# A change to a kernel

A Trainium2 kernel in Tile for eight cores. Each change is traced through the code before it is run; then its result is given, and at the end why.

## The inputs

From the reference program:

~~~python
kernel_name = 'mk_vit_tower_d1_tok_img768_r4_1c338b'
~~~

The reference program's inputs, by name, type and shape, before any split over the cores:

~~~text
x: bfloat16 [32, 3, 96, 96]
L0_tok_ln1_w: bfloat16 [768]
L0_tok_ln1_b: bfloat16 [768]
L0_tok_W: bfloat16 [768, 192]
L0_tok_b: bfloat16 [192]
L0_tok_ln2_w: bfloat16 [192]
L0_tok_ln2_b: bfloat16 [192]
L0_tok_cls: bfloat16 [1, 192]
L0_tok_pos: bfloat16 [37, 192]
L0_attn_A_re: bfloat16 [192, 64]
L0_attn_A_im: bfloat16 [192, 64]
L0_attn_B_mat: bfloat16 [192, 64]
L0_attn_C_mat: bfloat16 [192, 64]
L0_attn_delta: bfloat16 [192]
L0_ffn_gate_weight: bfloat16 [16, 192]
L0_ffn_Wg: bfloat16 [16, 768, 192]
L0_ffn_Wu: bfloat16 [16, 768, 192]
L0_ffn_Wd: bfloat16 [16, 192, 768]
L0_ffn_Ws_g: bfloat16 [384, 192]
L0_ffn_Ws_u: bfloat16 [384, 192]
L0_ffn_Ws_d: bfloat16 [192, 384]
~~~

## The kernel

This version passes the check below. Parts that the changes do not touch are left out, as marked.

~~~python
import ml_dtypes
import numpy as np
from concourse import bass, mybir
BF = mybir.dt.bfloat16
FP = mybir.dt.float32
ALU = mybir.AluOpType
AF = mybir.ActivationFunctionType
ALL = [list(range(8))]
P = 128
D = 192
H = 96
ROWS = 74
TOK = 148
NT = 8 * TOK
CAP = 148
NF = 37
# ... lines 17 to 30 left out
class Packed:
    def __init__(self):
        self.parts, self.at, self.n = [], {}, 0
    def add(self, name, a):
        a = np.asarray(a, np.float32)
        rows = a.shape[0]
        flat = a.reshape(rows, -1)
        full = np.zeros((P, flat.shape[1]), np.float32)
        full[:rows] = flat
        if full.shape[1] % 2:
            full = np.concatenate([full, np.zeros((P, 1), np.float32)], 1)
        self.at[name] = (rows, self.n, flat.shape[1])
        self.parts.append(full)
        self.n += full.shape[1]
    def array(self, dtype):
        return np.ascontiguousarray(np.concatenate(self.parts, 1).astype(dtype))
def build_constants():
    early, dft, late, fp, pick = Packed(), Packed(), Packed(), Packed(), Packed()
# ... lines 49 to 72 left out
    ex = np.arange(P) // 64
# ... lines 74 to 85 left out
    slot = np.full((P, 3), -7.0)
# ... lines 87 to 90 left out
    fp.add("slot", slot)
    late.add("sel", (np.arange(156)[None, :] == first[:, None] + 8).astype(np.float32))
    selc = np.zeros((32, TOK))
    for p in range(32):
        selc[p, NF * (p % 4)] = 1
    late.add("selc", selc)
    hs = np.zeros((ROWS, 2, TOK))
# ... lines 98 to 105 stand in the diff
    fp.add("reset", np.tile(reset.reshape(1, -1), (P, 1)))
    fp.add("thr0", (-1 + rep * step[0])[:, None])
    for k in range(2):
        fp.add("c%d" % k, (rep * step[k + 1] - step[k] - rep * step[k])[:, None])
    return early, dft, late, fp, pick, step
EARLY, DFT, LATE, FPC, PICK, STEP = build_constants()
def kernel(tc, ins, outs):
    nc = tc.nc
    ET = mybir.EngineType
    ins = {k: v[tuple(slice(None) for _ in v.shape)] for k, v in ins.items()}
    out = outs[0][:, :, :]
    V, S, G, T, SP = nc.vector, nc.scalar, nc.gpsimd, nc.tensor, nc.sync
    early_d = nc.inline_tensor(EARLY.array(ml_dtypes.bfloat16), name="c_early")
# ... lines 119 to 129 stand in the diff
            return sb.tile(shape, dt, name=name)
        def const(tile, packed, name):
# ... lines 132 to 139 stand in the diff
        names = ["L0_attn_A_re", "L0_attn_A_im", "L0_attn_B_mat", "L0_attn_C_mat"]
        dl = st("dl", [12, 2], BF)
        W = st("W", [P, 2, 3, D], BF)
        wb = st("wb", [P, 2, 2, 3], BF)
        cf = st("cf", [P, FPC.n], FP)
        b0 = st("b0", [1, D], BF)
        SP.dma_start(out=dl[:], in_=ins["L0_attn_delta"].rearrange("(i a) -> i a", a=2))
        for k in (1, 0):
            SP.dma_start(out=abcd[:, k, :], in_=ins[names[k]].rearrange("(i a) n -> i (a n)", a=2))
        SP.dma_start(out=W[:].rearrange("p h c d -> p h (c d)"), in_=ins["L0_tok_W"].rearrange("(h p c) d -> p h (c d)", h=2, c=3))
        SP.dma_start(out=cf[:], in_=fp_d[:, :])
        SP.dma_start(out=wb[:, 0], in_=ins["L0_tok_ln1_w"].rearrange("(h p c) -> p h c", h=2, c=3))
        for k in (2, 3):
            SP.dma_start(out=abcd[:, k, :], in_=ins[names[k]].rearrange("(i a) n -> i (a n)", a=2))
        G.dma_start(out=wb[:, 1], in_=ins["L0_tok_ln1_b"].rearrange("(h p c) -> p h c", h=2, c=3))
        G.dma_start(out=b0[:], in_=ins["L0_tok_b"].unsqueeze(0))
        w2 = st("w2", [ROWS, D], BF)
        G.dma_start(out=w2[:], in_=ins["L0_tok_ln2_w"].unsqueeze(0).broadcast_to([ROWS, D]))
# ... lines 158 to 162 left out
        G.dma_start(out=pos[:], in_=ins["L0_tok_pos"].unsqueeze(0).broadcast_to([2, NF, D]))
        Wsg = st("Wsg", [P, 3, D], BF)
        Wsu = st("Wsu", [P, 3, D], BF)
        Wsd = st("Wsd", [96, 2, 384], BF)
        Wg = st("Wg", [P, 2, 6, D], BF)
        Wu = st("Wu", [P, 2, 6, D], BF)
        Wd = st("Wd", [96, 2, 2, 768], BF)
        cd = st("cd", [P, DFT.n], BF)
        SP.dma_start(out=cd[:], in_=dft_d[:, :])
        gw = st("gw", [16, D], BF)
        SP.dma_start(out=gw[:], in_=ins["L0_ffn_gate_weight"])
        SP.dma_start(out=Wg[:].rearrange("p e i d -> p e (i d)"), in_=ins["L0_ffn_Wg"].rearrange("e (p i) d -> p e (i d)", i=6))
        SP.dma_start(out=Wu[:].rearrange("p e i d -> p e (i d)"), in_=ins["L0_ffn_Wu"].rearrange("e (p i) d -> p e (i d)", i=6))
# ... lines 176 to 182 stand in the diff
        SP.dma_start(out=Wsd[:], in_=ins["L0_ffn_Ws_d"].rearrange("(h p) f -> p h f", h=2))
        ident = const(ce, EARLY, "ident")
        half = const(ce, EARLY, "half")
        fwd = const(cd, DFT, "fwd").rearrange("p (e f) -> p e f", e=2)
        inv = const(cd, DFT, "inv").rearrange("p (e r) -> p e r", e=2)
        fk3 = const(cd, DFT, "fk3").rearrange("p (i f) -> p i f", i=3)
# ... lines 189 to 197 stand in the diff
        V.memset(epsc[:, 0:1], EPS)
        V.memset(epsc[:, 1:2], EPS * EPS)
# ... lines 200 to 203 left out
        V.memset(e32[:, 32:33], 1.0)
        zrow = st("zrow", [1, 2 * D], BF)
        V.memset(zrow[:], 0.0)
        x2 = st("x2", [ROWS, 2, XW], BF)
        G.memset(x2[:, :, D:D + 2], 0.0)
        pfil = pfp.tile([P, 512], FP, name="pfil")
        def warm(n, cols=512):
            for _ in range(n):
                T.matmul(pfil[:, 0:cols], lhsT=onesb, rhs=wsrc[:, 0:cols], start=True, stop=True)
        WgT = st("WgT", [96, 2, 2, 6, P], BF)
        WuT = st("WuT", [96, 2, 2, 6, P], BF)
        WdT = st("WdT", [P, 2, 6, D], BF)
        WsgT = st("WsgT", [96, 2, 3, P], BF)
        WsuT = st("WsuT", [96, 2, 3, P], BF)
        WsdT = st("WsdT", [P, 3, D], BF)
# ... lines 219 to 232 stand in the diff
                    src, dst = (Wg, WgT) if which == "g" else (Wu, WuT)
                    for i in range(6):
                        T.transpose(out=pt[0:96, i * P:(i + 1) * P], in_=src[:, e, i, h * 96:(h + 1) * 96], identity=ident)
                    copy(dst[:, h, e], pt[0:96, 0:768].rearrange("p (i f) -> p i f", i=6))
                else:
                    for ii in range(3):
                        for hh in range(2):
                            T.transpose(out=pt[:, ii * D + hh * 96:ii * D + hh * 96 + 96], in_=Wd[:, e, hh, 3 * h + ii::6], identity=ident[0:96, 0:96])
                    copy(WdT[:, e, 3 * h:3 * h + 3, :], pt[:, 0:576].rearrange("p (i d) -> p i d", i=3))
            def flip_shared(src, dst, nm, copy):
                pt = ps("pt" + nm, BF)
                if nm == "sd":
                    for i in range(3):
                        for h in range(2):
                            T.transpose(out=pt[:, i * D + h * 96:i * D + h * 96 + 96], in_=Wsd[:, h, i::3], identity=ident[0:96, 0:96])
                    copy(WsdT[:], pt[:, 0:576].rearrange("p (i d) -> p i d", i=3))
                else:
                    for h in range(2):
                        for i in range(3):
# ... lines 252 to 284 stand in the diff
            ang = st("ang", [P, 2, 12, 13])
            angk = st("angk", [P, 2, 12, 13])
# ... lines 287 to 293 stand in the diff
            V.scalar_tensor_tensor(dA[:, 1], prm[:, 1, :], float(1 / (2 * np.pi)), prm[:, 4, :], ALU.mult, ALU.mult)
            V.tensor_tensor(dA[:, 0], prm[:, 0, :], prm[:, 4, :], ALU.mult)
            V.tensor_copy(w1f[:], wb[:, 0].rearrange("p h c -> p (h c)"))
            V.tensor_tensor(ang[:, 0], dA[:, 1, :].unsqueeze(2).broadcast_to([P, 12, 13]), mb, ALU.mult)
            G.tensor_tensor(argr[:], dA[:, 0, :].unsqueeze(2).broadcast_to([P, 12, 13]), mb, ALU.mult)
            scale_w(0)
            V.tensor_scalar(ang[:, 1], ang[:, 0], 0.25, None, ALU.add)
            scale_w(1)
# ... lines 302 to 319 stand in the diff
            lnv = st("lnv", [1, TOK])
            V.tensor_scalar(negmu[:], pr1[0:1, 0:TOK], -1.0 / 768, None, ALU.mult)
            V.tensor_copy(wbl[:, :, 0], wb[:, 0].rearrange("p h c -> p (h c)"))
            V.tensor_tensor(musq[:], negmu[:], negmu[:], ALU.mult)
            V.tensor_copy(wbl[:, :, 32], wb[:, 1].rearrange("p h c -> p (h c)"))
# ... lines 325 to 347 stand in the diff
            for j in range(2):
                T.matmul(pe[0:ROWS, j:j + 1], lhsT=varr[:, j * ROWS:(j + 1) * ROWS], rhs=epsc[0:1, 0:1], start=True, stop=True)
            for j in range(2):
                js = slice(j * ROWS, (j + 1) * ROWS)
                T.matmul(py[j][0:ROWS, 0:D], lhsT=rows[:, 1, js], rhs=csb[:, 1, :], start=False, stop=True)
            pcol = st("pcol", [ROWS, 2])
            S.activation(pcol[:], pe[0:ROWS, 0:2], AF.Identity, bias=epsc[0:ROWS, 1:2])
# ... lines 355 to 375 left out
            V.tensor_tensor(t[8], t[8], t[9], ALU.subtract)
# ... lines 377 to 379 left out
            V.tensor_tensor(ca[:], za, t[6].unsqueeze(1).unsqueeze(3).broadcast_to([P, 2, 12, 7]), ALU.mult)
            V.tensor_tensor(cb[:], za, t[8].unsqueeze(1).unsqueeze(3).broadcast_to([P, 2, 12, 7]), ALU.mult)
# ... lines 382 to 393 stand in the diff
                for k in range(2):
# ... lines 395 to 399 left out
            with tc.collective(replica_groups=ALL, shared_outs=[kall[:]], sems=1, stream="k") as cc:
# ... lines 401 to 410 stand in the diff
                S.activation(lnb[:, n, j:j + 1], mv[:, 1:2], AF.Ln, bias=bias)
                S.activation(rs[:], lnb[:, n, j:j + 1], AF.Exp, scale=-0.5)
# ... lines 413 to 435 stand in the diff
            kf = st("kf", [111, D], BF)
            S.copy(kf[:].rearrange("p (g i a) -> p i g a", i=3, a=2), pkf[0:111, 0:D].rearrange("p (i g a) -> p i g a", i=3, a=2))
            pu = [ps("pu0"), ps("pu1")]
            for j in range(2):
# ... lines 440 to 458 stand in the diff
            for j in range(2):
                V.tensor_scalar(x2[:, j, 0:D], h1[:, j], mv4[j][:, 0:1], rs4[j][:], ALU.subtract, ALU.mult)
            xt = st("xt", [96, 2, 2, ROWS], BF)
            pxt = ps("pxt", BF)
            for j in range(2):
                for h in range(2):
                    o = (h * 2 + j) * ROWS
                    T.transpose(out=pxt[0:96, o:o + ROWS], in_=x2[:, j, h * 96:(h + 1) * 96], identity=ident[0:ROWS, 0:ROWS])
            V.tensor_copy(xt[:], pxt[0:96, 0:4 * ROWS].rearrange("p (h j r) -> p h j r", h=2, j=2))
# ... lines 468 to 487 stand in the diff
                cc.wait_inc(cc.sems[0], inc, acquire=[x2_all])
            for k in range(2):
# ... lines 490 to 535 stand in the diff
                        qk = st("qk%d" % k, [P, 1])
                        G.tensor_tensor(qk[:], thr, const(cf, FPC, "c%d" % k), ALU.add)
                        nx = st("thr%d" % (k + 1), [P, 1])
                        V.scalar_tensor_tensor(nx[:], pn[:, k:k + 1], STEP[k], qk[:], ALU.mult, ALU.add)
                        thr = nx[:]
# ... lines 541 to 562 stand in the diff
                base = -1.0 - STEP[0] - STEP[1]
                V.scalar_tensor_tensor(mk[:, 0], tot, base, sT[:], ALU.add, ALU.is_lt)
                V.scalar_tensor_tensor(ge[:], tot, base - STEP[2], sT[:], ALU.add, ALU.is_le)
                V.tensor_tensor(mk[:, 1], ge[:], mk[:, 0], ALU.subtract)
                scn = st("scn", [P, 4, 10], BF)
                V.tensor_tensor_scan(scn[:].rearrange("p s i -> p (s i)"), const(cf, FPC, "reset"), mk[:].rearrange("p k e i -> p (k e i)"), 0.0, ALU.mult, ALU.add)
                T.matmul(pn[:, 16:20], lhsT=tri, rhs=scn[:, :, 9], start=True, stop=False)
                T.matmul(pn[:, 18:20], lhsT=onesb, rhs=scn[:, 0:2, 9], start=False, stop=True)
                pf_ = st("pfx", [P, 4, 10])
                V.tensor_tensor(pf_[:], scn[:], pn[:, 16:20].unsqueeze(2).broadcast_to([P, 4, 10]), ALU.add)
# ... lines 573 to 609 stand in the diff
                T.transpose(out=pqt[0:20, 0:P], in_=qb[:], identity=ident)
                qt = st("qt", [20, P], BF)
                S.copy(qt[:], pqt[0:20, 0:P])
                SP.dma_start(out=q_d, in_=qt[:])
                qrow = st("qrow", [P, 3, 1280], BF)
                SP.dma_start(out=qrow[:, 0:2, :].rearrange("p e n -> p (e n)"), in_=q_d.rearrange("a p -> (a p)").unsqueeze(0).broadcast_to([P, 2560]))
                SP.dma_start(out=qrow[0:64, 2, :], in_=q_d.rearrange("(e i) p -> e (i p)", e=2).unsqueeze(1).broadcast_to([2, 32, 1280]))
                act = st("act", [P, 2, 6, 160], BF)
                orow = st("orow", [P, 3, D], BF)
# ... lines 619 to 634 stand in the diff
                        T.matmul(po[:, 0:D], lhsT=act[:, e, i, main[e]], rhs=WdT[:, e, i, :], start=i == 0, stop=i == 5)
                    S.mul(orow[:, e, :], po[:, 0:D], sgc[:, e:e + 1])
                    tl = slice(32 * e, 32 * e + 32)
                    for i in range(6):
                        T.matmul(poc[tl, 32:32 + D], lhsT=act[:, e, i, tail[e]], rhs=WdT[:, e, i, :], start=i == 0, stop=i == 5)
                    V.tensor_scalar(orow[tl, 2, :], poc[tl, 32:32 + D], sgc[tl, 2:3], None, ALU.mult)
# ... lines 641 to 647 stand in the diff
                        V.tensor_scalar(oh[0:n, i, e, :], (iota, iota2)[e][0:n], qq[0:n, e, i:i + 1], None, ALU.is_equal)
                        for h in range(2):
# ... lines 650 to 689 stand in the diff
                for gi, grp in enumerate(groups):
                    n9 = min(len(grp), 9 - grp[0])
                    yps.append(st("yp%d" % gi, [P, n9, D], BF))
                    rvs.append(st("rv%d" % gi, [P, n9, D], BF))
                with tc.collective(replica_groups=ALL, shared_outs=[r[:] for r in rvs] + [rc[:]], sems=4, stream="y") as cc:
                    incs = []
                    for gi, grp in enumerate(groups):
                        yp = yps[gi]
                        for a in range(0, len(grp), 2):
                            pt = ps("pyo%d" % grp[a])
# ... lines 700 to 707 left out
                            else:
                                S.copy(yp[:, 0, :], pt[:, 0:D])
                                V.tensor_copy(yc[:], pt[0:32, D:2 * D])
                        incs.append(cc.remote_dma_broadcast_einops(rvs[gi][:].rearrange("p i d -> p (i d)"), yp[:].rearrange("p i d -> p (i d)"),
                                                                   remote_sem=cc.sems[gi], rearrange="R (S p) f -> S (R p) f"))
                    incs.append(cc.remote_dma_broadcast_einops(rc[:], yc[:], remote_sem=cc.sems[3], rearrange="R (S p) f -> S (R p) f"))
                    for gi in range(4):
# ... lines 715 to 735 stand in the diff
                SP.dma_start(out=out.rearrange("b t d -> (b t d)").rearrange("(r p f) -> p r f", r=8, f=2 * D), in_=fall[:])
~~~

## The check

Each version is built for the chip and then run in the instruction-level simulator with its race detector on. The run must end, and the outputs must be finite and agree with the reference within bounds. A version can fail by a data race, a semaphore race, a deadlock, NaN or inf, wrong values, a read of memory that it has not written, or a refusal by the build. The simulator fills memory that was never written with NaN and refuses most reads of bytes that still belong to an earlier tile. Tile gives a tile its slot at its first write; tiles of one tag take their slots in the order in which the code first writes them, while other ready work may be reordered; a deadlock over slots is found when the kernel is built. The race detector takes semaphore waits and drains, with what follows from them, as order. Queue order serves between TensorE's matmuls and transposes, except in the row-tile case below; on another engine it does not order a compute instruction's write after an earlier compute instruction's read, whatever the distance. It also counts as data races, when nothing orders them, two engines on one PSUM bank and 32-partition quadrant, reads included; two matmuls from different row tiles of one tiling mode into one bank and quadrant; and two Pool instructions in which different Q7 cores both read or both write the same 16 partitions, the cores being counted from each operand's start partition. A wait on an engine's compute instruction covers its earlier compute instructions. Most reads of SBUF or PSUM bytes last written under another tensor's name are refused, padding included.

## Change 1, to the kernel above

~~~diff
--- before.py
+++ after.py
@@ -98,8 +98,9 @@
     for j in range(2):
         hs[np.arange(ROWS), j, j * ROWS + np.arange(ROWS)] = 1
     late.add("hs", hs)
-    pick.add("erow", np.stack([ex == 0, ex == 1]))
+    pick.add("erow", np.stack([ex == 0, ex == 0, ex == 1, ex == 1]))
     mult = np.concatenate([np.arange(6), 6 * np.arange(7)])
+    fp.add("odd", -(np.arange(32) % 2.0)[:, None])
     fp.add("mult", np.tile(mult, (P, 1)))
     reset = np.ones((4, 10))
     reset[:, 0] = 0
@@ -119,11 +120,11 @@
     dft_d = nc.inline_tensor(DFT.array(ml_dtypes.bfloat16), name="c_dft")
     late_d = nc.inline_tensor(LATE.array(ml_dtypes.bfloat16), name="c_late")
     fp_d = nc.inline_tensor(FPC.array(np.float32), name="c_fp")
-    pick_d = nc.inline_tensor(PICK.array(ml_dtypes.bfloat16)[0:2], name="c_pick")
+    pick_d = nc.inline_tensor(PICK.array(ml_dtypes.bfloat16)[0:4], name="c_pick")
     XW = D + 2 + 32
     x2_all = nc.dram_tensor("x2_all", [8, 2, ROWS, XW], BF)[:, :, :, :]
     q_d = nc.dram_tensor("q_d", [20, P], BF)[:, :]
-    pid = V.partition_id()
+    gpid = G.partition_id()
     with tc.sbuf_pool(name="sb", bufs=1) as sb, tc.psum_pool(name="pfill", bufs=1) as pfp, \
             tc.manual_schedule(engines={ET.PE, ET.Activation, ET.DVE, ET.SP, ET.Pool}):
         def st(name, shape, dt=FP):
@@ -132,8 +133,9 @@
             rows, at, n = packed.at[name]
             return tile[0:rows, at:at + n]
         S.preload_act_table_set("silu_and_others")
-        X = st("X", [72, 16, 6, 16], BF)
-        SP.dma_start(out=X[:].rearrange("p a b c -> p (a b c)"), in_=ins["x"].rearrange("b c (nh ph) w -> (b c nh) (ph w)", ph=16))
+        X = [st("X%d" % j, [36, 16, 6, 16], BF) for j in range(2)]
+        for j in range(2):
+            SP.dma_start(out=X[j][:].rearrange("p a b c -> p (a b c)"), in_=ins["x"][2 * j:2 * j + 2].rearrange("b c (nh ph) w -> (b c nh) (ph w)", ph=16))
         ce = st("ce", [P, EARLY.n], BF)
         SP.dma_start(out=ce[:], in_=early_d[:, :])
         abcd = st("abcd", [12, 4, P], BF)
@@ -176,7 +178,7 @@
         SP.dma_start(out=Wsu[:], in_=ins["L0_ffn_Ws_u"].rearrange("(p i) d -> p i d", i=3))
         SP.dma_start(out=Wsg[:], in_=ins["L0_ffn_Ws_g"].rearrange("(p i) d -> p i d", i=3))
         cl = st("cl", [P, LATE.n], BF)
-        cp = st("cp", [2, PICK.n], BF)
+        cp = st("cp", [4, PICK.n], BF)
         SP.dma_start(out=cl[:], in_=late_d[:, :])
         SP.dma_start(out=cp[:], in_=pick_d[:, :])
         SP.dma_start(out=Wd[:].rearrange("p e h f -> p (e h) f"), in_=ins["L0_ffn_Wd"].rearrange("e (h p) f -> p (e h) f", h=2))
@@ -189,9 +191,10 @@
         wsrc = st("wsrc", [P, 512], BF)
         V.memset(wsrc[:], 1.0)
         onesb = wsrc[:, 0:P]
-        XT = [st("XT%d" % c, [P, TOK, 2], BF) for c in range(3)]
-        for c in range(3):
-            V.memset(XT[c][:, 0:TOK:NF, :], 0.0)
+        XT = [[st("XT%d%d" % (j, c), [P, ROWS, 2], BF) for c in range(3)] for j in range(2)]
+        for j in range(2):
+            for c in range(3):
+                V.memset(XT[j][c][:, 0:ROWS:NF, :], 0.0)
         rows = st("rows", [1, 2, TOK], BF)
         V.memset(rows[:], 0.0)
         epsc = st("epsc", [P, 2])
@@ -219,14 +222,14 @@
         ash = st("ash", [P, 3, TOK], BF)
         h1 = st("h1", [ROWS, 2, D])
         h1s = st("h1s", [ROWS, 2, 2, D], BF)
-        sent = st("sent", [16, 2, TOK], BF)
-        recv = st("recv", [2, 8, 2, TOK], BF)
+        sent = st("sent", [32, TOK], BF)
+        recv = st("recv", [4, 8, TOK], BF)
         xall = st("xall", [P, 9, XW], BF)
         xcls = st("xcls", [32, XW], BF)
         x2f = x2_all.rearrange("r j (e t) f -> (r j e) t f", e=2)
+        def ps(name, dt=FP):
+            return pp.tile([P, 512 if dt == FP else 1024], dt, name=name, tag="ps")
         with tc.psum_pool(name="p1", bufs=7) as pp:
-            def ps(name, dt=FP):
-                return pp.tile([P, 512 if dt == FP else 1024], dt, name=name, tag="ps")
             def flip_weight(which, e, h, copy):
                 pt = ps("pt%s%d%d" % (which, e, h), BF)
                 if which in "gu":
@@ -252,33 +255,39 @@
                             T.transpose(out=pt[0:96, (h * 3 + i) * P:(h * 3 + i + 1) * P], in_=src[:, i, h * 96:(h + 1) * 96], identity=ident)
                     copy(dst[:], pt[0:96, 0:768].rearrange("p (h i f) -> p h i f", h=2, i=3))
             warm(6)
-            XR = st("XR", [72, 6, 16, 16], BF)
-            V.tensor_copy(XR[:], X[:].rearrange("p ph nw pw -> p nw ph pw"))
-            XRf = XR[:].rearrange("p nw ph pw -> p (nw ph pw)")
-            pxt0 = ps("pxt0", BF)
-            for s in range(12):
-                T.transpose(out=pxt0[:, s * 72:(s + 1) * 72], in_=XRf[:, s * P:(s + 1) * P], identity=ident[0:72, 0:72])
-            pv = pxt0[:, 0:864].rearrange("p (s b c n) -> p c b n s", s=12, b=4, c=3)
-            def spread(c):
-                return XT[c][:].rearrange("p (b t) h -> p b (t h)", b=4)[:, :, 2:74].rearrange("p b (n s) -> p b n s", n=6)
-            V.tensor_copy(spread(0), pv[:, 0])
-            S.copy(spread(1), pv[:, 1])
-            V.tensor_copy(spread(2), pv[:, 2])
+            pxt0, XR = [], []
+            for j in range(2):
+                XR.append(st("XR%d" % j, [36, 6, 16, 16], BF))
+                V.tensor_copy(XR[j][:], X[j][:].rearrange("p ph nw pw -> p nw ph pw"))
+            for j in range(2):
+                pxt0.append(ps("pxt0%d" % j, BF))
+                XRf = XR[j][:].rearrange("p nw ph pw -> p (nw ph pw)")
+                for s in range(12):
+                    T.transpose(out=pxt0[j][:, s * 36:(s + 1) * 36], in_=XRf[:, s * P:(s + 1) * P], identity=ident[0:36, 0:36])
+            def spread(copy, j, c):
+                pv = pxt0[j][:, 0:432].rearrange("p (s b c n) -> p c b n s", s=12, b=2, c=3)
+                copy(XT[j][c][:].rearrange("p (b t) h -> p b (t h)", b=2)[:, :, 2:74].rearrange("p b (n s) -> p b n s", n=6), pv[:, c])
+            dlb = st("dlb", [12, 2, 64], BF)
+            V.tensor_copy(dlb[:], dl[:].unsqueeze(2).broadcast_to([12, 2, 64]))
+            for c in range(3):
+                spread(V.tensor_copy, 0, c)
             tp = ps("tpABC", BF)
             pd = ps("pdel")
-            dlb = st("dlb", [12, 2, 64], BF)
-            G.tensor_copy(dlb[:], dl[:].unsqueeze(2).broadcast_to([12, 2, 64]))
             prm = st("prm", [P, 5, 12])
             for k in (1, 0):
                 T.transpose(out=tp[:, k * 12:(k + 1) * 12], in_=abcd[:, k, :], identity=ident[0:12, 0:12])
             T.matmul(pd[:, 0:12], lhsT=dlb[:].rearrange("p a n -> p (a n)"), rhs=ident[0:12, 0:12], start=True, stop=True)
             S.copy(prm[:, 0:2, :], tp[:, 0:24].rearrange("p (k i) -> p k i", k=2))
             S.copy(prm[:, 4, :], pd[:, 0:12])
+            for c in range(3):
+                spread(S.copy, 1, c)
+            warm(2)
             for k in (2, 3):
                 T.transpose(out=tp[:, k * 12:(k + 1) * 12], in_=abcd[:, k, :], identity=ident[0:12, 0:12])
             pr1, pr2, pcb, pe = ps("pr1"), ps("pr2"), ps("pcb"), ps("pe")
-            for k in range(6):
-                T.matmul(pr1[0:1, 0:TOK], lhsT=onesb[:, 0:1], rhs=XT[k % 3][:, :, k // 3], start=k == 0, stop=k == 5)
+            for j in range(2):
+                for k in range(6):
+                    T.matmul(pr1[0:1, j * ROWS:(j + 1) * ROWS], lhsT=onesb[:, 0:1], rhs=XT[j][k % 3][:, :, k // 3], start=k == 0, stop=k == 5)
             mult = const(cf, FPC, "mult")
             dA = st("dA", [P, 2, 12])
             argr = st("argr", [P, 12, 13])
@@ -287,7 +296,7 @@
             w1f = st("w1f", [P, 6])
             Wp = st("Wp", [P, 6, D], BF)
             Wv = W[:].rearrange("p h c d -> p (h c) d")
-            X2 = [st("X2%d" % c, [P, TOK, 2], BF) for c in range(3)]
+            X2 = [[st("X2%d%d" % (j, c), [P, ROWS, 2], BF) for c in range(3)] for j in range(2)]
             def scale_w(k):
                 V.tensor_scalar(Wp[:, k, :], Wv[:, k, :], w1f[:, k:k + 1], None, ALU.mult)
             mb = mult.unsqueeze(1).broadcast_to([P, 12, 13])
@@ -302,18 +311,19 @@
             V.tensor_scalar(angk[:], ang[:], 12582912.0, 12582912.0, ALU.add, ALU.subtract)
             scale_w(2)
             V.tensor_tensor(ang[:], ang[:], angk[:], ALU.subtract)
+            S.copy(prm[:, 2:4, :], tp[:, 24:48].rearrange("p (k i) -> p k i", k=2))
             for k in (4, 5):
                 S.mul(Wp[:, k, :], Wv[:, k, :], w1f[:, k:k + 1])
-            S.activation(X2[1][:], XT[1][:], AF.Square)
+            for c in range(3):
+                S.activation(X2[1][c][:], XT[1][c][:], AF.Square)
             sc_ = st("sincos", [P, 2, 12, 13])
             S.activation(sc_[:], ang[:], AF.Sin, scale=6.283185)
             S.preload_act_table_set("natural_log_exp_and_others")
             mag = st("mag", [P, 12, 13])
             S.activation(mag[:], argr[:], AF.Exp)
-            S.copy(prm[:, 2:4, :], tp[:, 24:48].rearrange("p (k i) -> p k i", k=2))
             scale_w(3)
-            for c in (0, 2):
-                V.tensor_tensor(X2[c][:], XT[c][:], XT[c][:], ALU.mult)
+            for c in range(3):
+                V.tensor_tensor(X2[0][c][:], XT[0][c][:], XT[0][c][:], ALU.mult)
             negmu = st("negmu", [1, TOK])
             musq = st("musq", [1, TOK])
             varr = st("varr", [1, TOK])
@@ -325,23 +335,23 @@
             V.tensor_copy(rows[:, 0], negmu[:])
             py = [ps("py0"), ps("py1")]
             def embed(j):
-                js = slice(j * ROWS, (j + 1) * ROWS)
                 for k in range(6):
-                    T.matmul(py[j][0:ROWS, 0:D], lhsT=XT[k % 3][:, js, k // 3], rhs=Wp[:, k, :], start=k == 0, stop=False)
-            for k in (1, 4, 0, 3, 2, 5):
-                T.matmul(pr2[0:1, 0:TOK], lhsT=onesb[:, 0:1], rhs=X2[k % 3][:, :, k // 3], start=k == 1, stop=k == 5)
+                    T.matmul(py[j][0:ROWS, 0:D], lhsT=XT[j][k % 3][:, :, k // 3], rhs=Wp[:, k, :], start=k == 0, stop=False)
             embed(0)
+            for j in range(2):
+                for k in range(6):
+                    T.matmul(pr2[0:1, j * ROWS:(j + 1) * ROWS], lhsT=onesb[:, 0:1], rhs=X2[j][k % 3][:, :, k // 3], start=k == 0, stop=k == 5)
             for k in range(6):
                 T.matmul(pcb[0:33, 0:D], lhsT=wbl[:, k, :], rhs=Wv[:, k, :], start=k == 0, stop=False)
             T.matmul(pcb[0:33, 0:D], lhsT=e32[:], rhs=b0[:], start=False, stop=True)
             embed(1)
             csb = st("csb", [1, 2, D], BF)
-            S.copy(csb[:, 0, :], pcb[0:1, 0:D])
-            S.copy(csb[:, 1, :], pcb[32:33, 0:D])
             V.scalar_tensor_tensor(varr[:], pr2[0:1, 0:TOK], 1.0 / 768, musq[:], ALU.mult, ALU.subtract)
             S.activation(lnv[:], varr[:], AF.Ln, bias=epsc[0:1, 0:1])
             rv4 = rows[:, 1].rearrange("p (b t) -> p b t", b=4)[:, :, 1:NF]
             S.activation(rv4, lnv[:].rearrange("p (b t) -> p b t", b=4)[:, :, 1:NF], AF.Exp, scale=0.5)
+            S.copy(csb[:, 0, :], pcb[0:1, 0:D])
+            S.copy(csb[:, 1, :], pcb[32:33, 0:D])
             for j in range(2):
                 js = slice(j * ROWS, (j + 1) * ROWS)
                 T.matmul(py[j][0:ROWS, 0:D], lhsT=rows[:, 0, js], rhs=csb[:, 0, :], start=False, stop=False)
@@ -382,12 +392,15 @@
             ap = st("ap", [P, 2, 12, 7])
             V.tensor_tensor(ap[:, 0], ca[:, 0], cb[:, 1], ALU.add)
             V.tensor_tensor(ap[:, 1], ca[:, 1], cb[:, 0], ALU.subtract)
+            flip_weight("g", 0, 0, S.copy)
+            flip_weight("g", 0, 1, S.copy)
+            flip_weight("u", 0, 0, S.copy)
             tt = [st("tt1", [P, 12, 7, 6], BF), st("tt2", [P, 12, 7, 6], BF)]
             def outer(eng, k):
                 s = 1 - k
                 eng.tensor_tensor(tt[k][:], ap[:, s].unsqueeze(3).broadcast_to([P, 12, 7, 6]),
                                   zz[:, s, :, 0:6].unsqueeze(2).broadcast_to([P, 12, 7, 6]), ALU.mult)
-            outer(V, 1)
+            outer(G, 1)
             outer(V, 0)
             pk = ps("pk")
             for g in range(4):
@@ -401,10 +414,13 @@
                 inc = cc.remote_dma_broadcast_einops(kall[:], kmine[:], remote_sem=cc.sems[0], repeat="R p f -> S p R f")
                 cc.wait_inc(cc.sems[0], inc, acquire=[kall[:]])
             lnb = st("lnb", [ROWS, 4, 2])
-            def stats(n, j, src):
-                bs, mv = st("bs%d%d" % (n, j), [ROWS, 6]), st("mv%d%d" % (n, j), [ROWS, 2])
-                V.bn_stats(bs[:], src)
-                V.bn_aggr(mv[:], bs[:])
+            def stats(n, srcs):
+                bs = [st("bs%d%d" % (n, j), [ROWS, 6]) for j in range(2)]
+                mv = [st("mv%d%d" % (n, j), [ROWS, 2]) for j in range(2)]
+                for j in range(2):
+                    V.bn_stats(bs[j][:], srcs[j])
+                for j in range(2):
+                    V.bn_aggr(mv[j][:], bs[j][:])
                 return mv
             def rstd(n, j, mv, bias):
                 rs = st("rs%d%d" % (n, j), [ROWS, 1])
@@ -413,23 +429,23 @@
                 return rs
             zh = st("zh", [ROWS, 2, D])
             h0 = st("h0", [ROWS, 2, D])
-            mv2, rs2 = [], []
-            for j in range(2):
-                mv2.append(stats(0, j, py[j][0:ROWS, 0:D]))
+            mv2, rs2 = stats(0, [py[j][0:ROWS, 0:D] for j in range(2)]), []
+            for j in range(2):
                 rs2.append(rstd(0, j, mv2[j], pcol[:, j:j + 1]))
             for j in range(2):
                 V.scalar_tensor_tensor(zh[:, j], py[j][0:ROWS, 0:D], mv2[j][:, 0:1], w2[:], ALU.subtract, ALU.mult)
-            mv3, rs3 = [], []
             u = st("u", [ROWS, 2, D], BF)
             for j in range(2):
                 V.scalar_tensor_tensor(h0[:, j], zh[:, j], rs2[j][:], addt[:], ALU.mult, ALU.add)
-                mv3.append(stats(1, j, h0[:, j]))
+            flip_weight("u", 0, 1, S.copy)
+            mv3, rs3 = stats(1, [h0[:, j] for j in range(2)]), []
+            for j in range(2):
                 rs3.append(rstd(1, j, mv3[j], epsc[0:ROWS, 0:1]))
             pgt = ps("pgt", BF)
             for h in range(2):
                 T.transpose(out=pgt[0:96, h * 16:(h + 1) * 16], in_=gw[:, h * 96:(h + 1) * 96], identity=ident[0:16, 0:16])
-            gts = st("gts", [96, 2, 16], BF)
-            S.copy(gts[:], pgt[0:96, 0:32].rearrange("p (h e) -> p h e", h=2))
+            gts = st("gts", [96, 2, 16, 2], BF)
+            S.copy(gts[:], pgt[0:96, 0:32].rearrange("p (h e) -> p h e", h=2).unsqueeze(3).broadcast_to([96, 2, 16, 2]))
             pkf = ps("pkf")
             for i in range(3):
                 T.matmul(pkf[0:111, 64 * i:64 * i + 64], lhsT=fk3[:, i, :], rhs=kall[:].rearrange("p r f -> p (r f)"), start=True, stop=True)
@@ -440,19 +456,18 @@
                 V.tensor_scalar(u[:, j], h0[:, j], mv3[j][:, 0:1], rs3[j][:], ALU.subtract, ALU.mult)
                 for e in range(2):
                     T.matmul(pu[j][0:111, e * D:(e + 1) * D], lhsT=fwd[:, e, :], rhs=u[:, j, :], start=True, stop=True)
-            flip_weight("g", 0, 0, S.copy)
+            flip_weight("g", 1, 0, S.copy)
+            flip_weight("g", 1, 1, S.copy)
             Y = st("Y", [111, 2, 2, D], BF)
-            mv4, rs4 = [], []
             pi = [ps("pi0"), ps("pi1")]
             for j in range(2):
                 V.tensor_tensor(Y[:, j], pu[j][0:111, 0:2 * D].rearrange("p (e d) -> p e d", e=2), kf[:].unsqueeze(1).broadcast_to([111, 2, D]), ALU.mult)
                 for e in range(2):
                     T.matmul(pi[j][0:ROWS, 0:D], lhsT=inv[:, e, :], rhs=Y[:, j, e, :], start=e == 0, stop=e == 1)
-            flip_weight("g", 0, 1, S.copy)
-            flip_weight("u", 0, 0, S.copy)
             for j in range(2):
                 V.tensor_tensor(h1[:, j], h0[:, j], pi[j][0:ROWS, 0:D], ALU.add)
-                mv4.append(stats(2, j, h1[:, j]))
+            mv4, rs4 = stats(2, [h1[:, j] for j in range(2)]), []
+            for j in range(2):
                 rs4.append(rstd(2, j, mv4[j], epsc[0:ROWS, 0:1]))
             S.preload_act_table_set("silu_and_others")
             G.tensor_copy(h1s[:, :, 0], h1[:])
@@ -468,20 +483,19 @@
             xtf = xt[:].rearrange("p h j r -> p h (j r)")
             pg = ps("pg")
             for h in range(2):
-                T.matmul(pg[0:16, 0:TOK], lhsT=gts[:, h, :], rhs=xtf[:, h, :], start=h == 0, stop=h == 1)
-            th = st("th", [16, TOK])
-            S.activation(th[:], pg[0:16, 0:TOK], AF.Tanh, scale=0.5)
-            V.tensor_copy(sent[:, 0], th[:])
-            V.tensor_tensor(sent[:, 1], th[:], sent[:, 0], ALU.subtract)
+                T.matmul(pg[0:32, 0:TOK], lhsT=gts[:, h].rearrange("p e k -> p (e k)"), rhs=xtf[:, h, :], start=h == 0, stop=h == 1)
+            th = st("th", [32, TOK])
+            thh = st("thh", [32, TOK], BF)
+            S.activation(thh[:], pg[0:32, 0:TOK], AF.Tanh, scale=0.5)
+            S.activation(th[:], pg[0:32, 0:TOK], AF.Tanh, scale=0.5)
+            V.scalar_tensor_tensor(sent[:], thh[:], const(cf, FPC, "odd"), th[:], ALU.mult, ALU.add)
             with tc.collective(replica_groups=ALL, shared_outs=[recv[:]], sems=1, stream="th") as cc:
-                inc = cc.remote_dma_broadcast_einops(recv[:].rearrange("p r k t -> p r (k t)"), sent[:].rearrange("p k t -> p (k t)"),
-                                                     remote_sem=cc.sems[0], rearrange="R (S e) f -> S e R f")
+                inc = cc.remote_dma_broadcast_einops(recv[:], sent[:], remote_sem=cc.sems[0], rearrange="R (S e) f -> S e R f")
                 cc.wait_inc(cc.sems[0], inc, acquire=[recv[:]])
-            flip_weight("u", 0, 1, S.copy)
+            warm(1)
             pst = ps("pst", BF)
             for j in range(2):
-                for k in range(2):
-                    T.transpose(out=pst[0:ROWS, (2 * j + k) * 16:(2 * j + k + 1) * 16], in_=sent[:, k, j * ROWS:(j + 1) * ROWS], identity=ident[0:16, 0:16])
+                T.transpose(out=pst[0:ROWS, j * 32:(j + 1) * 32], in_=sent[:, j * ROWS:(j + 1) * ROWS], identity=ident[0:32, 0:32])
             V.tensor_copy(x2[:, :, D + 2:XW], pst[0:ROWS, 0:64].rearrange("p (j c) -> p j c", j=2))
             with tc.collective(replica_groups=ALL, shared_outs=[x2_all], sems=1, stream="x2") as cc:
                 inc = cc.remote_dma_broadcast_einops(x2_all, x2[:], remote_sem=cc.sems[0], repeat="R p j f -> S R j p f")
@@ -490,46 +504,57 @@
                 SP.dma_start(out=xall[k * 64:(k + 1) * 64],
                              in_=x2f[k * 16:(k + 1) * 16, 1:NF, :].rearrange("a (q i) f -> a q i f", i=9))
             SP.dma_start(out=xcls[:], in_=x2f[:, 0, :])
-            flip_weight("g", 1, 0, S.copy)
-            flip_shared(Wsu, WsuT, "su", V.tensor_copy)
             G.tensor_tensor(h1s[:, :, 1], h1[:], h1s[:, :, 0], ALU.subtract)
+            flip_weight("u", 1, 0, S.copy)
         blk, tri, iota, iota2 = (const(cl, LATE, n) for n in ("blk", "tri", "iota", "iota2"))
         emask = const(cl, LATE, "emask").rearrange("p (k e) -> p k e", k=3)
-        with tc.psum_pool(name="pfin", bufs=1) as pfo, tc.psum_pool(name="pscan", bufs=1) as psn:
-            pf = pfo.tile([P, 512], FP, name="pf")
+        hs = const(cl, LATE, "hs").rearrange("p (j n) -> p j n", j=2)
+        with tc.psum_pool(name="pn", bufs=1) as psn:
             pn = psn.tile([P, 512], FP, name="pn")
-            hs = const(cl, LATE, "hs").rearrange("p (j n) -> p j n", j=2)
-            def residual():
-                T.matmul(pf[0:ROWS, 0:2 * D], lhsT=zrow[:, 0:ROWS], rhs=zrow[:], start=True, stop=False)
-                for o in range(2):
-                    for j in range(2):
-                        for k in range(2):
-                            T.matmul(pf[0:ROWS, o * D:(o + 1) * D], lhsT=hs[:, j, o::2], rhs=h1s[:, j, k, :], start=False, stop=False)
-            ND = 672
-            NA = NT - ND
-            with tc.psum_pool(name="prows", bufs=1) as prw:
-                srow = prw.tile([P, 1536], FP, name="srow")
+            with tc.psum_pool(name="prows", bufs=1) as prw, tc.psum_pool(name="pspare", bufs=2) as pp:
+                ND = 672
+                NA = NT - ND
+                srow = [prw.tile([P, 1024], FP, name="srow0"), prw.tile([P, 512], FP, name="srow1")]
+                acc2 = prw.tile([P, 512], FP, name="acc2")
                 erow = const(cp, PICK, "erow")
                 at = 0
                 while at < NT:
                     r, off = divmod(at, TOK)
-                    n = min((r + 1) * TOK - at, 512 - at % 512)
-                    for k in range(2):
-                        T.matmul(srow[:, at:at + n], lhsT=erow, rhs=recv[:, r, k, off:off + n], start=k == 0, stop=k == 1)
+                    g, col = (0, at) if at < ND else (1, at - ND)
+                    n = min((r + 1) * TOK - at, 512 - col % 512, (ND if g == 0 else NT) - at)
+                    T.matmul(srow[g][:, col:col + n], lhsT=erow, rhs=recv[:, r, off:off + n], start=True, stop=True)
                     at += n
-                acc2 = prw.tile([P, 512], FP, name="acc2")
                 junk = st("junk", [P, ND], BF)
                 junka = st("junka", [P, NA], BF)
                 thr = const(cf, FPC, "thr0")
+                sgs, ups = st("sgs", [P, 3 * TOK], BF), st("ups", [P, 3 * TOK], BF)
+                def shared_up():
+                    pgs, pus = ps("pgs"), ps("pus")
+                    for wt, pd_ in ((WsgT, pgs), (WsuT, pus)):
+                        for i in range(3):
+                            for h in range(2):
+                                T.matmul(pd_[:, i * TOK:(i + 1) * TOK], lhsT=wt[:, h, i, :], rhs=xtf[:, h, :], start=h == 0, stop=h == 1)
+                    S.activation(sgs[:], pgs[:, 0:3 * TOK], AF.Silu)
+                    S.copy(ups[:], pus[:, 0:3 * TOK])
+                    G.tensor_tensor(ash[:].rearrange("p i t -> p (i t)"), sgs[:], ups[:], ALU.mult)
+                extra = [lambda: flip_shared(Wsu, WsuT, "su", S.copy), lambda: flip_shared(Wsg, WsgT, "sg", S.copy), shared_up]
                 for k in range(3):
+                    if k == 2:
+                        sT = st("sT", [P, 2, 10])
+                        G.memset(sT[:], -3.0)
+                        c0 = D + 2 + gpid * 4
+                        sv = xall[:, :, bass.ds(c0, 4)].rearrange("p i (e k) -> p e i k", k=2)
+                        G.tensor_tensor(sT[:, :, 0:9], sv[:, :, :, 0], sv[:, :, :, 1], ALU.add)
+                        sv = xcls[:, bass.ds(c0, 4)].rearrange("p (e k) -> p e k", k=2)
+                        G.tensor_tensor(sT[0:32, :, 9], sv[:, :, 0], sv[:, :, 1], ALU.add)
+                        for e in range(2):
+                            G.tensor_scalar(xall[:, :, D + e], sT[:, e, 0:9], 0.5, 0.5, ALU.mult, ALU.add)
+                            G.tensor_scalar(xcls[:, D + e:D + e + 1], sT[0:32, e, 9:10], 0.5, 0.5, ALU.mult, ALU.add)
                     cnt, sga = st("cnt%d" % k, [P, 1]), st("sga%d" % k, [P, 1])
-                    V.tensor_scalar(junk[:], srow[:, 0:ND], thr, -(CAP - NA / 2.0), ALU.is_ge, ALU.add, accum_out=cnt[:])
-                    S.activation(junka[:], srow[:, ND:NT], AF.Sign, scale=-1.0, bias=thr, accum_out=sga[:])
+                    V.tensor_scalar(junk[:], srow[0][:, 0:ND], thr, -(CAP - NA / 2.0), ALU.is_ge, ALU.add, accum_out=cnt[:])
+                    S.activation(junka[:], srow[1][:, 0:NA], AF.Sign, scale=-1.0, bias=thr, accum_out=sga[:])
+                    extra[k]()
                     if k < 2:
-                        if k == 0:
-                            residual()
-                        else:
-                            warm(3)
                         ind = st("ind%d" % k, [P, 1], BF)
                         V.scalar_tensor_tensor(ind[:], sga[:], 0.5, cnt[:], ALU.mult, ALU.is_le)
                         T.matmul(pn[:, k:k + 1], lhsT=blk, rhs=ind[:], start=True, stop=True)
@@ -541,22 +566,13 @@
                         indb = st("indb%d" % k, [P, 2], BF)
                         G.tensor_tensor(indb[:], ind[:].broadcast_to([P, 2]), emask[:, k], ALU.mult)
                         T.matmul(acc2[:, 0:2], lhsT=onesb, rhs=indb[:], start=k == 0, stop=False)
+                        warm(2)
                     else:
-                        warm(3)
                         ind = st("ind%d" % k, [P, 1])
                         indb = st("indb%d" % k, [P, 2], BF)
                         V.scalar_tensor_tensor(ind[:], sga[:], 0.5, cnt[:], ALU.mult, ALU.is_le)
                         V.tensor_scalar(indb[:], emask[:, k], ind[:], None, ALU.mult)
                         T.matmul(acc2[:, 0:2], lhsT=onesb, rhs=indb[:], start=False, stop=True)
-                warm(3)
-                sT = st("sT", [P, 2, 10])
-                G.memset(sT[:], -3.0)
-                c0, c1 = D + 2 + pid * 2, D + 18 + pid * 2
-                V.tensor_tensor(sT[:, :, 0:9].rearrange("p e i -> p i e"), xall[:, :, bass.ds(c0, 2)], xall[:, :, bass.ds(c1, 2)], ALU.add)
-                V.tensor_tensor(sT[0:32, :, 9], xcls[:, bass.ds(c0, 2)], xcls[:, bass.ds(c1, 2)], ALU.add)
-                for e in range(2):
-                    G.tensor_scalar(xall[:, :, D + e], sT[:, e, 0:9], 0.5, 0.5, ALU.mult, ALU.add)
-                    G.tensor_scalar(xcls[:, D + e:D + e + 1], sT[0:32, e, 9:10], 0.5, 0.5, ALU.mult, ALU.add)
                 mk = st("mk", [P, 2, 2, 10], BF)
                 ge = st("ge", [P, 2, 10], BF)
                 tot = acc2[:, 0:2].unsqueeze(2).broadcast_to([P, 2, 10])
@@ -573,37 +589,12 @@
                 V.tensor_tensor(pf_[:], pf_[:], mk[:].rearrange("p k e i -> p (k e) i"), ALU.mult)
                 qq = st("qq", [P, 2, 10])
                 V.tensor_tensor(qq[:], pf_[:, 0:2], pf_[:, 2:4], ALU.add)
-            with tc.psum_pool(name="p3", bufs=5) as pp:
-                def ps(name, dt=FP):
-                    return pp.tile([P, 512 if dt == FP else 1024], dt, name=name, tag="ps")
-                def flip_late(e, h, copy):
-                    pt = ps("ptd%d%d" % (e, h), BF)
-                    for ii in range(3):
-                        for hh in range(2):
-                            T.transpose(out=pt[:, ii * D + hh * 96:ii * D + hh * 96 + 96], in_=Wd[:, e, hh, 3 * h + ii::6], identity=ident[0:96, 0:96])
-                    copy(WdT[:, e, 3 * h:3 * h + 3, :], pt[:, 0:576].rearrange("p (i d) -> p i d", i=3))
-                def flip_shared_late(nm, copy):
-                    pt = ps("pt" + nm, BF)
-                    for i in range(3):
-                        for h in range(2):
-                            if nm == "sd":
-                                T.transpose(out=pt[:, i * D + h * 96:i * D + h * 96 + 96], in_=Wsd[:, h, i::3], identity=ident[0:96, 0:96])
-                            else:
-                                T.transpose(out=pt[0:96, (h * 3 + i) * P:(h * 3 + i + 1) * P], in_=Wsg[:, i, h * 96:(h + 1) * 96], identity=ident)
-                    if nm == "sd":
-                        copy(WsdT[:], pt[:, 0:576].rearrange("p (i d) -> p i d", i=3))
-                    else:
-                        copy(WsgT[:], pt[0:96, 0:768].rearrange("p (h i f) -> p h i f", h=2, i=3))
-                def flip_gate_late(copy):
-                    pt = ps("ptg11", BF)
-                    for i in range(6):
-                        T.transpose(out=pt[0:96, i * P:(i + 1) * P], in_=Wg[:, 1, i, 96:192], identity=ident)
-                    copy(WgT[:, 1, 1], pt[0:96, 0:768].rearrange("p (i f) -> p i f", i=6))
-                def flip_up(h, copy):
-                    pt = ps("ptu1%d" % h, BF)
-                    for i in range(6):
-                        T.transpose(out=pt[0:96, i * P:(i + 1) * P], in_=Wu[:, 1, i, h * 96:(h + 1) * 96], identity=ident)
-                    copy(WuT[:, h, 1], pt[0:96, 0:768].rearrange("p (i f) -> p i f", i=6))
+            with tc.psum_pool(name="pfin", bufs=1) as pfo, tc.psum_pool(name="p3", bufs=4) as pp:
+                pf = [pfo.tile([P, 512], FP, name="pf%d" % o) for o in range(2)]
+                for o in range(2):
+                    for j in range(2):
+                        for k in range(2):
+                            T.matmul(pf[o][0:ROWS, 0:D], lhsT=hs[:, j, o::2], rhs=h1s[:, j, k, :], start=j == 0 and k == 0, stop=False)
                 qb = st("qb", [P, 20], BF)
                 G.tensor_copy(qb[:], qq[:].rearrange("p e i -> p (e i)"))
                 pqt = ps("pqt", BF)
@@ -619,16 +610,18 @@
                 sgc = st("sgc", [P, 4])
                 poc = pn
                 main, tail = (slice(0, P), slice(32, 160)), (slice(P, 160), slice(0, 32))
-                def up(e):
-                    for k in range(2):
-                        pg_, pu_ = ps("peg%d%d" % (e, k)), ps("peu%d%d" % (e, k))
-                        for wt, pd_ in ((WgT, pg_), (WuT, pu_)):
-                            for ii in range(3):
-                                for h in range(2):
-                                    T.matmul(pd_[:, ii * 160:(ii + 1) * 160], lhsT=wt[:, h, e, 3 * k + ii, :], rhs=xg[0:96, e, h, :], start=h == 0, stop=h == 1)
-                        sg_ = st("sge%d%d" % (e, k), [P, 480], BF)
-                        S.activation(sg_[:], pg_[:, 0:480], AF.Silu)
-                        V.tensor_tensor(act[:, e, 3 * k:3 * k + 3, :].rearrange("p i c -> p (i c)"), sg_[:], pu_[:, 0:480], ALU.mult)
+                pups = {}
+                def up_mm(e, k):
+                    pups[e, k] = ps("peg%d%d" % (e, k)), ps("peu%d%d" % (e, k))
+                    for wt, pd_ in zip((WgT, WuT), pups[e, k]):
+                        for ii in range(3):
+                            for h in range(2):
+                                T.matmul(pd_[:, ii * 160:(ii + 1) * 160], lhsT=wt[:, h, e, 3 * k + ii, :], rhs=xg[0:96, e, h, :], start=h == 0, stop=h == 1)
+                def up_act(e, k):
+                    pg_, pu_ = pups[e, k]
+                    sg_ = st("sge%d%d" % (e, k), [P, 480], BF)
+                    S.activation(sg_[:], pg_[:, 0:480], AF.Silu)
+                    V.tensor_tensor(act[:, e, 3 * k:3 * k + 3, :].rearrange("p i c -> p (i c)"), sg_[:], pu_[:, 0:480], ALU.mult)
                 def down(e):
                     po = ps("po%d" % e)
                     for i in range(6):
@@ -641,7 +634,7 @@
                 oh = st("oh", [P, 10, 2, 160], BF)
                 xg = st("xg", [98, 2, 2, 160], BF)
                 e2 = const(cl, LATE, "e2")
-                for e in range(2):
+                def gather(e):
                     pxg = [ps("pxg%d0" % e), ps("pxg%d1" % e)]
                     for i in range(10):
                         n = P if i < 9 else 32
@@ -650,40 +643,39 @@
                             m = 96 + 2 * h
                             lhsT = xall[:, i, h * 96:h * 96 + m] if i < 9 else xcls[:, h * 96:h * 96 + m]
                             T.matmul(pxg[h][0:m, 0:160], lhsT=lhsT, rhs=oh[0:n, i, e, :], start=i == 0, stop=i == 9)
-                    V.tensor_copy(xg[0:96, e, 0, :], pxg[0][0:96, 0:160])
+                    (V.tensor_copy if e == 0 else S.copy)(xg[0:96, e, 0, :], pxg[0][0:96, 0:160])
                     S.copy(xg[:, e, 1, :], pxg[1][0:98, 0:160])
-                    if e == 0:
-                        flip_gate_late(S.copy)
-                        up(0)
-                        flip_up(0, S.copy)
-                        flip_up(1, S.copy)
-                        flip_late(0, 0, S.copy)
-                        flip_late(0, 1, S.copy)
+                gather(0)
+                flip_weight("u", 1, 1, S.copy)
+                up_mm(0, 0)
+                up_mm(0, 1)
+                gather(1)
+                up_act(0, 0)
+                up_act(0, 1)
+                flip_weight("d", 0, 0, S.copy)
+                flip_weight("d", 0, 1, V.tensor_copy)
                 for e in range(2):
                     T.matmul(pn[:, 24 + e:25 + e], lhsT=xg[96:98, e, 1, main[e]], rhs=e2[96:98, e:e + 1], start=True, stop=True)
                     T.matmul(pn[32 * e:32 * e + 32, 26:27], lhsT=xg[96:98, e, 1, tail[e]], rhs=e2[96:98, e:e + 1], start=True, stop=True)
                 S.copy(sgc[:, 0:2], pn[:, 24:26])
                 S.copy(sgc[0:64, 2:3], pn[0:64, 26:27])
-                up(1)
-                flip_late(1, 0, S.copy)
-                flip_late(1, 1, S.copy)
+                up_mm(1, 0)
+                up_act(1, 0)
+                flip_weight("d", 1, 0, S.copy)
+                up_mm(1, 1)
+                up_act(1, 1)
+                flip_weight("d", 1, 1, V.tensor_copy)
                 down(0)
-                flip_shared_late("sg", S.copy)
-                flip_shared_late("sd", S.copy)
+                flip_shared(Wsd, WsdT, "sd", S.copy)
                 ohT = st("ohT", [P, 3, 1280], BF)
                 slot = const(cf, FPC, "slot")
                 for k in range(3):
                     m = P if k < 2 else 64
                     V.tensor_scalar(ohT[0:m, k, :], qrow[0:m, k, :], slot[0:m, k:k + 1], None, ALU.is_equal)
                 down(1)
-                pgs, pus = ps("pgs"), ps("pus")
-                for wt, pd_ in ((WsgT, pgs), (WsuT, pus)):
+                for o in range(2):
                     for i in range(3):
-                        for h in range(2):
-                            T.matmul(pd_[:, i * TOK:(i + 1) * TOK], lhsT=wt[:, h, i, :], rhs=xtf[:, h, :], start=h == 0, stop=h == 1)
-                sgs = st("sgs", [P, 3 * TOK], BF)
-                S.activation(sgs[:], pgs[:, 0:3 * TOK], AF.Silu)
-                V.tensor_tensor(ash[:].rearrange("p i t -> p (i t)"), sgs[:], pus[:, 0:3 * TOK], ALU.mult)
+                        T.matmul(pf[o][0:ROWS, 0:D], lhsT=ash[:, i, o::2], rhs=WsdT[:, i, :], start=False, stop=False)
                 groups = [[0, 1, 2, 3], [4, 5, 6, 7], [8, 9]]
                 yps, rvs = [], []
                 yc, rc = st("yc", [32, D], BF), st("rc", [32, D], BF)
@@ -715,21 +707,18 @@
                         cc.wait_inc(cc.sems[gi], incs[gi], acquire=[(rvs + [rc])[gi][:]])
                 sel, selc = const(cl, LATE, "sel"), const(cl, LATE, "selc")
                 fin = st("fin", [ROWS, 2, D], BF)
-                for o in range(2):
-                    for i in range(3):
-                        T.matmul(pf[0:ROWS, o * D:(o + 1) * D], lhsT=ash[:, i, o::2], rhs=WsdT[:, i, :], start=False, stop=False)
                 fall = st("fall", [ROWS, 8, 2 * D], BF)
                 for gi, grp in enumerate(groups):
                     for o in range(2):
-                        acc = pf[0:ROWS, o * D:(o + 1) * D]
+                        acc = pf[o][0:ROWS, 0:D]
                         for a, i in enumerate(grp):
                             if i < 9:
                                 at = 8 + o - i
                                 T.matmul(acc, lhsT=sel[:, at:at + 2 * ROWS - 1:2], rhs=rvs[gi][:, a, :], start=False, stop=False)
                             else:
-                                T.matmul(acc, lhsT=selc[:, o::2], rhs=rc[:], start=False, stop=o == 1)
-                V.tensor_copy(fin[:, 0], pf[0:ROWS, 0:D])
-                S.copy(fin[:, 1], pf[0:ROWS, D:2 * D])
+                                T.matmul(acc, lhsT=selc[:, o::2], rhs=rc[:], start=False, stop=True)
+                V.tensor_copy(fin[:, 0], pf[0][0:ROWS, 0:D])
+                S.copy(fin[:, 1], pf[1][0:ROWS, 0:D])
                 with tc.collective(replica_groups=ALL, shared_outs=[fall[:]], sems=1, stream="fin") as cc:
                     inc = cc.remote_dma_broadcast_einops(fall[:], fin[:].rearrange("p j f -> p (j f)"), remote_sem=cc.sems[0], repeat="R p f -> S p R f")
                     cc.wait_inc(cc.sems[0], inc, acquire=[fall[:]])
~~~

### Trace

1. Hunks in order.
   - Constants: `erow` grows to four rows, a new `odd` column joins the fp pack, and `pick_d`/`cp` take 4 rows.
   - `pid` on V becomes `gpid` on G.
   - `X`, `XR`, `XT`, `X2` and `pxt0` are split by `j`.
   - `ps` moves out of the `p1` pool block, and `sent`/`recv` become [32,148] and [4,8,148].
   - The order of `pr1`, `pr2`, `embed` and the `csb` copies changes.
   - Weight flips move earlier, `outer(G, 1)` replaces the V form, and `stats` takes both sources.
   - `gts` is doubled; `th`/`thh`/`sent` are computed on 32 rows; `pst` is transposed in 32-wide pieces.
   - `srow` is split into two tiles, a `pspare` pool (2 slots) is added, `shared_up` moves into the threshold rounds, and `sT` goes to Pool.
   - `pf` becomes two one-bank tiles, and `p3` shrinks from 5 to 4 slots.
   - `up` is split into `up_mm` and `up_act`, and `gather(1)` is placed between them.

2. Input split. `X[j]` has rows (b c nh) = 2·3·6 = 36. `XR[j]` gives 12 slices of 128 columns, each transposed to 36 columns, 432 in all, read as s=12, b=2, c=3, n=6. The destination `XT[j][c]` is 2·37 tokens by 2 halves; `(t h)` is 74 wide and `[2:74]` is 72 = 6·12. The class tokens at 0 and 37 are zeroed by `memset(XT[j][c][:, 0:ROWS:NF, :], 0.0)`. All columns are written before `pr1` reads them.

3. `p1` slots, 7 of them. First writes run pxt00, pxt01, tpABC, pdel, pr1, py0, pr2: seven. Then pcb can take pxt00, whose last reader is `spread(V.tensor_copy, 0, c)`, written earlier. py1 can take pxt01 (the `spread(S.copy, 1, c)` copies) or pdel, and pe another freed slot, tpABC being done at the moved `S.copy(prm[:, 2:4, :], ...)`. Every release precedes its need on the page. Later, py0 and py1 stay live to `zh`, leaving five slots for ptg00, ptg01, ptu00, pk, ptu01, pgt, pkf; each is copied out soon after it is written. pu0 and pu1 with ptg10, ptg11, pi0, pi1 make six live at most. No cycle shows here.

4. Gate values. Does the hi/lo interleave agree end to end? `gts` is (e k), so row 2e+k of `pg` repeats expert e. `thh*odd+th` with `odd = -(p%2)` gives th rounded to bf16 on even rows and th−thh on odd rows. `"R (S e) f -> S e R f"` hands core S rows 4S..4S+3: expert 0 hi, lo, expert 1 hi, lo. `erow` has rows for ex 0, 0, 1, 1, so one K=4 matmul forms hi+lo. In `x2` the columns are D+2+2e+k, and `c0 = D + 2 + gpid * 4` with four columns fits the `(e k)` split. The values agree.

5. `srow`. At 592, r=4, n = min(740−592, 512−80, 672−592) = 80, landing at columns 592..671 of srow0. At 672, off=80, col=0, n=68. The last trip, at=1036, r=7, col=364, has n=148 ending at 512 = NA. No piece crosses a bank, and each column is written before it is read.

6. Bank totals. In the threshold block: pfil 1, pn 1, srow0 2, srow1 1, acc2 1, pspare 2, total 8. In the last block: pfil 1, pn 1, pf 2, p3 4, total 8. Both fill PSUM exactly, which explains the cut to four slots.

7. `pspare` with 2 slots: ptsu and ptsg are each released by an `S.copy`, then pgs and pus take them and are read by Silu and `S.copy(ups...)`. WsuT and WsgT are written at k=0 and k=1, ahead of `shared_up` at k=2. `G.tensor_tensor(ash...)` has SBUF operands only, so the Pool ban on PSUM is respected. The `sT` instructions on Pool all start at partition 0, so each core keeps its own 16 partitions.

8. `pf`. The first matmul into each bank has `start=j == 0 and k == 0` over all 74 rows and 192 columns, and the rest accumulate. The Trainium skill's PSUM page says a first_mm clears a whole bank's bits on the written quadrants; with one bank per `o`, neither start can disturb the other. `stop=True` falls on i=9 for each `o`. This is sound.

9. `p3` with four slots, first trips:
   - pqt takes slot 1.
   - `gather(0)`: pxg00 slot 2, pxg01 slot 3.
   - `flip_weight("u", 1, 1, S.copy)`: ptu11 slot 4.
   - `up_mm(0, 0)`: peg00 and peu00 reuse slots freed by `S.copy(qt...)` and the `xg` copies of e=0.
   - `up_mm(0, 1)`: peg01 and peu01 take the last two, freed by the second `xg` copy and ptu11's copy.

   The tiles peg00, peu00, peg01, peu01 now hold all four slots.

10. Next in the code is `gather(1)`, whose `pxg = [ps("pxg10"...), ps("pxg11"...)]` needs two more slots of the tag `ps`. Who frees one? The peg tiles are read only by `S.activation(sg_[:], pg_[:, 0:480], AF.Silu)`, and the peu tiles only by the V multiply that takes that `sg_`. Both stand in `up_act(0, 0)` and `up_act(0, 1)`, after `gather(1)`.

11. Could S run the Silu first anyway? Inside `gather(1)`, S has `S.copy(xg[0:96, e, 0, :], pxg[0]...)` (the e=1 choice is S.copy) and `S.copy(xg[:, e, 1, :], pxg[1]...)`, written ahead of both Silus. The body stands in `tc.manual_schedule(engines={ET.PE, ET.Activation, ET.DVE, ET.SP, ET.Pool})`, which by its name and engine list keeps each engine's written order. The Trainium skill's PSUM page calls the ScalarE queue strict FIFO, so the chip does not lift the Silu over the copies either.

12. The ring closes. The pxg10 matmul waits for a slot; the slot waits for Silu of peg00; that Silu stands behind the S copies of pxg10 and pxg11; those wait for the pxg matmuls. The old code had five slots, finished each `up` pair with its reads, and opened the next gather only afterwards, so it never needed this. Only a scheduler free to move Silu ahead of the copies would escape, and `ET.Activation` in the manual set speaks against that.

13. Remaining places. The later sequence (ptd00, ptd01, peg10, peu10, ptd10, peg11, peu11, ptd11, po0, ptsd, po1) has its reads close behind each write. `ohT`, `slot` and `qrow` are unchanged in content.

14. Weighing. Values, indices and bank totals hold up; no unordered access was found. The one fault is the slot cycle at pxg10, certain under the written engine order and met while the kernel is built, before any simulation. The forecast is a deadlock over the `ps` slots of `p3`; the residual doubt is whether the scheduler would reorder Activation work.

Verdict before the run: it deadlocks (chance of passing: 12 in 100).

### Result

The version deadlocked.

~~~text
concourse.bass_interp.DeadlockException: Deadlock detected!
Tile pxg10_815 (needed by I-818, InstMatmult from kernel.py::645) is waiting for a slot of tag 'ps' of pool 'p3' (bufs=4); all of that tag's slots are held by peg00_787, peg01_801, peu00_788, peu01_802.
If the tiles on a line above must be live at the same time, raise bufs= for their tag or give some of them another tag.
Core 0, ins I-819, InstMatmult from kernel.py::645 deadlocked waiting for instruction I-818, InstMatmult from kernel.py::645 to start in instruction I-819
Core 0, ins I-821, InstMatmult from kernel.py::645 deadlocked waiting for instruction I-819, InstMatmult from kernel.py::645 to start in instruction I-821
Core 0, ins I-825, InstMatmult from kernel.py::645 deadlocked waiting for instruction I-818, InstMatmult from kernels/tile_own_5
~~~

## Trying a fix

Steps 9 to 12 found this. The message's pxg10_815, due at I-818, wants a fifth slot of `p3` (bufs=4) while peg00_787, peu00_788, peg01_801, peu01_802 hold all four. Running `up_act(0, 0)` before `gather(1)` frees the two slots that pxg10 and pxg11 need.

~~~diff
--- before.py
+++ after.py
@@ -650,6 +650,6 @@
                 up_mm(0, 0)
                 up_mm(0, 1)
+                up_act(0, 0)
                 gather(1)
-                up_act(0, 0)
                 up_act(0, 1)
                 flip_weight("d", 0, 0, S.copy)
~~~

Silu and the V multiply of pair (0, 0) depend only on finished matmuls, so peg00 and peu00 are released before pxg10 and pxg11 are first written. With peg01 and peu01 that makes four live, exactly the four slots; PSUM stays at eight banks. After the S copies, `up_act(0, 1)` frees the rest, and later tiles are read soon after writing. The remaining doubt is a race or value fault that the build deadlock hid. Chance of passing: 85 in 100.

The patched version passed the check.

The pass confirms that the swap clears the wait at pxg10 and that the check finds no second fault behind it; the patched version was not run on a chip. The patch cures the fault. It gives up a part of the planned overlap: the first matmuls of `gather(1)` now wait for the reads of peg00 and peu00, while `up_act(0, 1)` still follows the gather. No other printed place needs mending.

## Why change 1 failed

The deciding rule is that a slot held by a tile comes free only after the tile's last reader, so, where the engines keep their written order and no other slot of the tag can come free, that reader must not stand behind work that waits for the slot. It comes from the message and the code. That Activation keeps its written order is read from the `tc.manual_schedule` line. The earlier kernel was protected by `up`, which read each pair at once, before the second gather.

The trace in hindsight. The forecast was right, by the right cause. Steps 9 and 10 decided it, and they hold. Recounted: banks 1+1+2+1+1+2 = 8 and 1+1+2+4 = 8; pieces of 80, 68 and 148 columns, the last ending at 512; 12·36 = 432.

Step 11 rested on a guess from the name and engine list of `tc.manual_schedule`. The deadlock settles the doubt in steps 12 and 14: the Silu was not moved ahead of the copies. The deadlock itself did not test the data checks of steps 2, 4, 5 and 8. The patched version ran the same lines and passed, which agrees with them.

To carry over. When a change splits a produce-and-consume helper and puts another allocator of the same tag between the halves, count the live tiles at that point against bufs. Then check whether a releasing instruction stands on its engine behind readers of the tiles still waiting, or waits for an instruction that does, as the V multiply waits for the Silu here.
